# A change to a kernel

A Trainium2 kernel in raw Bass. Each change is traced through the code before it is run; then its result is given, and at the end why.

## The inputs

From the reference program:

~~~python
kernel_name = 'mk_vit_tower_d1_tok_img768_r4_1b4a77'
~~~

The reference program's inputs, by name, type and shape:

~~~text
x: float32 [32, 3, 96, 96]
L0_tok_W_repr: float32 [5, 3]
L0_tok_b_repr: float32 [5]
L0_tok_W_proj: float32 [5, 192, 256]
L0_tok_b_proj: float32 [5, 192]
L0_attn_W_qkv: float32 [2304, 192]
L0_attn_W_out: float32 [192, 768]
L0_ffn_gate_w: float32 [192, 8]
L0_ffn_gate_b: float32 [8]
L0_ffn_w1: float32 [8, 192, 768]
L0_ffn_b1: float32 [8, 768]
L0_ffn_w2: float32 [8, 768, 192]
L0_ffn_b2: float32 [8, 192]
~~~

## The kernel

This version passes the check below. Parts that the changes do not touch are left out, as marked.

~~~python
from contextlib import ExitStack
import numpy as np
import concourse.bass as bass
from concourse import mybir
ALU = mybir.AluOpType
ACT = mybir.ActivationFunctionType
AX = mybir.AxisListType
F32 = mybir.dt.float32
F32R = mybir.dt.float32r
BF16 = mybir.dt.bfloat16
U32 = mybir.dt.uint32
I32 = mybir.dt.int32
IMAGES, CHANNELS, SIDE, PATCH = 32, 3, 96, 16
GRID = SIDE // PATCH
PER_IMAGE = GRID * GRID
TOKENS = IMAGES * PER_IMAGE
REPR, D = 5, 192
HEADS, DH = 12, 64
HD = HEADS * DH
EXPERTS, FF = 8, 768
P = 128
NB = 4
BT = TOKENS // NB
TT = 96
NT = BT // TT
KX = CHANNELS * PATCH * PATCH // P
DA, DB = 128, 64
PAIRS = HEADS // 2
GROUPS = [(0, 108), (108, 108), (216, 72)]
GMAX = 108
HQ = 4
UNITS = [(q, g) for q in range(HEADS // HQ) for g in range(len(GROUPS))]
NU = len(UNITS)
# ... lines 34 to 37 left out
SLOT = 128
FFT = (TOKENS + EXPERTS * (SLOT - 1)) // SLOT
FCH = FF // P
SPARE_ROW = TOKENS
# ... lines 42 to 47 stand in the diff
    order = []
    for s in range(2 * len(GROUPS)):
# ... lines 50 to 59 left out
        order += [("gt", 0), ("gt", 1), ("gt", 2), ("lg",), ("rk",)]
    return order
# ... lines 62 to 68 stand in the diff
def product(key, b, opening=False):
    if opening:
        n, blocks = OPENING.index(key), 0
    elif isinstance(b, int) and b == NB - 1:
        n, blocks = len(OPENING) + FINAL.index(key), b
    else:
        n, blocks = len(OPENING) + MIDDLE.index(key), b
    return n % len(ACC), n // len(ACC) + blocks * (len(MIDDLE) // len(ACC))
def build(nc, xT, w_proj, w_repr, b_repr, b_proj, w_qkv, w_out, gate_w, gate_b, w1, b1, w2, b2, out):
    table = nc.dram_tensor("token_table", [TOKENS + 1, 2 * D], F32, kind="Internal").ap()
    perm = nc.dram_tensor("expert_lists", [LISTS + SPARE_SLOTS, 1], U32, kind="Internal").ap()
# ... lines 80 to 108 stand in the diff
        before = sb("before", [TT, TT], BF16)
        all1 = sb("all1", [TT, TT], BF16)
        minus_half = sb("minus_half", [TT, 1])
        iota_i = sb("iota_i", [TT, 16], I32)
        iota = sb("iota", [TT, 16])
        tok_i = sb("tok_i", [TT, NT], I32)
        tok_f = sb("tok_f", [TT, NT])
        xb = sb("xb", [P, KX, BT])
        h = sb("h", [TT, NT, D])
# ... lines 118 to 130 stand in the diff
        share = sb("share", [GMAX, 3, HQ])
        rows = sb("rows", [TT, NT, 2 * D])
        xn = rows[:, :, D:2 * D]
        xn2A = sb("xn2A", [DA, BT])
        xn2B = sb("xn2B", [DB + 1, BT])
# ... lines 136 to 160 left out
        tile_expert = sb("tile_expert", [1, FFT], I32)
        tile_row = sb("tile_row", [1, FFT], I32)
        ids = sb("ids", [SLOT, FFT], U32)
        zeros = sb("zeros", [1, 2 * D])
# ... lines 165 to 172 stand in the diff
        hid = [qTf[:, 0:FF], qTf[:, FF:2 * FF]]
        hidT = [kTf[:, 0:FF], kTf[:, FF:2 * FF]]
        b2s = kTf[:, 2 * FF:2 * FF + EXPERTS * D].rearrange("p (e d) -> p e d", e=EXPERTS)
        res = [oTf[:, i * D:(i + 1) * D] for i in range(4)]
# ... lines 177 to 187 stand in the diff
        free = [sem(f"acc_free{i}") for i in ACC]
        sc_full, sc_free = sem("sc_full"), sem("sc_free")
        tr_full, tr_free = sem("tr_full"), sem("tr_free")
        av_full, av_free = sem("av_full"), sem("av_free")
        top_ready = sem("top_ready")
        exp_ready = sem("exp_ready")
        probs_ready = sem("probs_ready")
# ... lines 195 to 200 stand in the diff
        place_ready = sem("place_ready")
        rows_sent = sem("rows_sent")
        lists_sent = sem("lists_sent")
# ... lines 204 to 216 stand in the diff
        yo_free = sem("yo_free")
        out_sent = [sem(f"out_sent{i}") for i in range(4)]
        def acc(bank):
            return psum[:, ACC[bank], :]
# ... lines 221 to 223 left out
        def all_taken(eng, keys, b, opening=False, following=None):
            last = {}
# ... lines 226 to 230 left out
        def complete(eng, slot):
            bank, before_it = slot
            eng.wait_ge(full[bank], before_it + 1)
        def passed(name, eng):
            eng.sem_inc(waited[name], 1)
        def unit(u):
            q, g = UNITS[u]
            return (q, g) + GROUPS[g]
        block = ctx.enter_context(nc.Block())
# ... lines 240 to 253 stand in the diff
            sp.dma_start(gwB[DB:DB + 1, :], gate_b).then_inc(wo_here, 16)
            sp.wait_ge(consts_ready, 1)
            sp.dma_start(perm.rearrange("(p c) o -> p (c o)", c=PERM_COLS), spare[:, :]).then_inc(inits_out, 16)
            sp.dma_start(table[SPARE_ROW:SPARE_ROW + 1, :], zeros[:, :]).then_inc(inits_out, 16)
            def body(b, last):
                if not last:
                    sp.wait_ge(xn_ready, NT * b + NT)
                    sp.dma_start(xb[:, :, :], xT[b + 1]).then_inc(x_here, 16)
                sp.wait_ge(rows_ready, NT * b + NT + 1)
                sp.dma_start(table[bass.ds(b * BT, BT), :].rearrange("(t p) d -> p t d", p=TT),
                             rows[:, :, :]).then_inc(rows_sent, 16)
            with sp.Fori(0, NB - 1) as b:
# ... lines 266 to 271 stand in the diff
            sp.wait_ge(tiles_ready, 1)
            for j in range(FFT):
                row = sp.value_load(tile_row[0:1, j:j + 1], min_val=0, max_val=LISTS)
                sp.dma_start(ids[:, j:j + 1], perm[bass.ds(row, SLOT), :]).then_inc(ids_here[j], 16)
        @block.tensor
        def _(pe):
# ... lines 278 to 281 left out
            def tokens(t, slot):
                dst = into(slot)
                for k in range(KX):
                    mm = pe.matmul(dst[0:TT, 0:D], xb[:, k, t * TT:(t + 1) * TT], weff[:, k // 2, k % 2, :],
                                   start=(k == 0), stop=(k == KX - 1))
                mm.then_inc(full[slot[0]], 1)
            def turn_xn(t, slot, ready, src, col):
                dst = into(slot)
                pe.wait_ge(*ready)
                pe.transpose(dst[0:DA, 0:TT], src[:, t, col:col + DA], ident[0:TT, 0:TT])
                pe.transpose(dst[0:DB, TT:2 * TT], src[:, t, col + DA:col + D],
                             ident[0:TT, 0:TT]).then_inc(full[slot[0]], 1)
            def split_product(dst, parts):
                for i, (lhsT, rhs) in enumerate(parts):
                    mm = pe.matmul(dst, lhsT, rhs, start=(i == 0), stop=(i == len(parts) - 1))
                return mm
            def heads(which, c, slot):
                dst = into(slot)
                col = (0 if which == "q" else HD) + c * P
# ... lines 301 to 307 stand in the diff
                col = 2 * HD + f * (HD // 2)
# ... lines 309 to 315 stand in the diff
                for i in range(2):
                    c = 2 * q + i
                    mm = pe.matmul(psum[0:n, SC_BANK, 2 * i * n:2 * (i + 1) * n].rearrange("p (i n) -> p i n", i=2), qT[:, c, t0:t0 + n],
                                   kT[:, c, :, t0:t0 + n], start=True, stop=True)
                mm.then_inc(sc_full, 1)
            def turn_probs(u, b):
                q, g, t0, n = unit(u)
                pe.wait_ge(probs_ready, NU * b + u + 1)
                pe.wait_ge(tr_free, NU * b + u + 1)
                for i in range(HQ):
                    mm = pe.transpose(psum[0:n, TR_BANK, i * n:(i + 1) * n], probs[0:n, u % 3, i * n:(i + 1) * n],
                                      ident[0:n, 0:n])
                mm.then_inc(tr_full, 1)
            def attend(u, b):
                q, g, t0, n = unit(u)
                pe.wait_ge(tr_free, NU * b + u + 2)
                pe.wait_ge(av_free, NU * b + u + 1)
                for i in range(2):
                    c = 2 * q + i
                    mm = pe.matmul(psum[:, AV_BANK, 2 * i * n:2 * (i + 1) * n], v[0:n, g, c * P:(c + 1) * P],
                                   probsT[0:n, u % 3, 2 * i * n:2 * (i + 1) * n], start=True, stop=True)
                mm.then_inc(av_full, 1)
            def project(t, slot, b):
                dst = into(slot)
                pe.wait_ge(av_free, NU * b + NU + 1)
                for c in range(PAIRS):
                    mm = pe.matmul(dst[0:TT, 0:D], oT[:, c, t * TT:(t + 1) * TT], wo[:, c, :],
                                   start=(c == 0), stop=(c == PAIRS - 1))
                mm.then_inc(full[slot[0]], 1)
            def gate(b):
                slot = product(("lg",), b)
                all_taken(pe, [("gt", t) for t in range(NT)], b, following=slot)
                dst = into(slot)
                for t in range(NT):
                    pe.matmul(dst[0:TT, t * EXPERTS:(t + 1) * EXPERTS], xn2A[:, t * TT:(t + 1) * TT], gwA[:, :],
                              start=True, stop=False)
                    mm = pe.matmul(dst[0:TT, t * EXPERTS:(t + 1) * EXPERTS], xn2B[:, t * TT:(t + 1) * TT], gwB[:, :],
                                   start=False, stop=True)
                mm.then_inc(full[slot[0]], 1)
            def ranks(b):
                slot = product(("rk",), b)
                dst = into(slot)
                pe.wait_ge(onehot_ready, b + 1)
                for t in range(NT):
# ... lines 360 to 363 left out
                    pe.matmul(dst[0:TT, col:col + EXPERTS], before[:, :], onehot[:, t, :], start=(t == 0), stop=True)
                col = NT * EXPERTS
                for t in range(NT):
# ... lines 367 to 383 stand in the diff
            pe.wait_ge(wq_split, 2)
            all_taken(pe, [("xt", t) for t in range(NT)], 0, opening=True)
# ... lines 386 to 391 stand in the diff
            def start_taken(b, opening):
                all_taken(pe, [(w, c) for c in range(2) for w in "qk"] +
                          [("v", g, f) for g in range(3) for f in range(2)], b, opening)
            def body(b, last):
                for s in range(NU + LAG_AV):
# ... lines 397 to 403 left out
                    elif s < 9 and not last:
                        if s == 6:
                            pe.wait_ge(x_here, 16 * b + 32)
# ... lines 407 to 442 left out
            def turn_x(r, i):
                j = r * 4 + i
                pe.wait_ge(xg_here[i % 4], r * 16 + 16 * (i // 4 + 1))
                pe.wait_ge(fx_ready, j)
                pe.transpose(psum[0:DA, 7, 0:SLOT], xg[i % 4][:, D:D + DA], ident[:, :])
                pe.transpose(psum[0:DB, 7, SLOT:2 * SLOT], xg[i % 4][:, D + DA:2 * D],
                             ident[:, :]).then_inc(fxt_full, 1)
            def up(r, i):
                j = r * 4 + i
                e = pe.value_load(tile_expert[0:1, bass.ds(j, 1)], min_val=0, max_val=EXPERTS - 1)
# ... lines 453 to 462 stand in the diff
                pe.wait_ge(hidt_ready, j + 1)
                for c in range(FCH):
                    mm = pe.transpose(psum[:, 4 + c // 4, (c % 4) * P:(c % 4 + 1) * P],
                                      hid[i % 2][:, c * P:(c + 1) * P], ident[:, :])
                mm.then_inc(hidt_full, 1)
            def down(r, i):
# ... lines 469 to 472 left out
                for c in range(FCH):
                    mm = pe.matmul(psum[:, 6, 0:D], hidT[i % 2][:, c * P:(c + 1) * P],
# ... lines 475 to 481 stand in the diff
            def four_tiles(r, last):
                for i in range(4):
                    turn_hidden(r, i)
                    if not last or i < 3:
                        up(r, i + 1)
                    if not last or i < 2:
                        turn_x(r, i + 2)
                    down(r, i)
            with pe.Fori(0, FFT // 4 - 1) as r:
                four_tiles(r, False)
            four_tiles(FFT // 4 - 1, True)
        @block.scalar
# ... lines 494 to 507 stand in the diff
            def take_k(c, slot):
                complete(act, slot)
                src = acc(slot[0])
                for i in range(2):
                    rows_ = slice(DH * i, DH * (i + 1))
                    cp = act.copy(kT[rows_, c, i, :], src[rows_, 0:BT])
# ... lines 514 to 520 stand in the diff
            def body(b, last):
                for s in range(NU + LAG_AV):
# ... lines 523 to 525 left out
                    if LAG_T <= s < NU + LAG_T:
                        u = s - LAG_T
                        q, g, t0, n = unit(u)
                        act.wait_ge(tr_full, NU * b + u + 1)
                        act.copy(probsT[0:n, u % 3, 0:HQ * n], psum[0:n, TR_BANK, 0:HQ * n]).then_inc(tr_free, 1)
                    if s >= LAG_AV:
                        u = s - LAG_AV
                        q, g, t0, n = unit(u)
                        act.wait_ge(av_full, NU * b + u + 1)
                        src = psum[:, AV_BANK, 0:HQ * n].rearrange("p (c i n) -> p c i n", c=2, i=2)
                        for i in range(2):
                            rows_ = slice(DH * i, DH * (i + 1))
                            cp = act.copy(oT[rows_, 2 * q:2 * q + 2, t0:t0 + n], src[rows_, :, i, :])
                        cp.then_inc(av_free, 1)
                    if s < NU:
                        q, g, t0, n = unit(s)
                        act.wait_ge(top_ready, NU * b + s + 1)
                        for i in range(HQ):
                            head = probs[0:n, s % 3, i * n:(i + 1) * n]
# ... lines 545 to 553 stand in the diff
                    slot = product(("gt", t), b)
                    complete(act, slot)
# ... lines 556 to 573 stand in the diff
            def own(ins):
                ins.then_inc(dve_step, 1)
                steps[0] += 1
                dve.wait_ge(dve_step, steps[1] + steps[0])
# ... lines 578 to 581 left out
            def layernorm(dst, src, kind, t, n_before):
                dve.wait_ge(ln_rstd, n_before + 1)
                return dve.tensor_scalar(dst, src, mv[:, kind, t, 0:1], rstd[:, kind, t:t + 1],
                                         ALU.subtract, ALU.mult)
            def take_tokens(t, slot, n_before):
                complete(dve, slot)
# ... lines 588 to 601 stand in the diff
                dve.tensor_copy(v[0:n, g, f * (HD // 2):(f + 1) * (HD // 2)],
                                acc(slot[0])[0:n, 0:HD // 2]).then_inc(free[slot[0]], 1)
            dve.sem_inc(sc_free, 1)
            dve.sem_inc(rows_ready, 1)
# ... lines 606 to 622 stand in the diff
                    else:
                        ins = dve.scalar_tensor_tensor(weff[:, c, :, :], wp[:, :, r, :], wr[:, s:s + 1],
# ... lines 625 to 648 stand in the diff
            before_blocks = steps[0]
            def body(b, last):
# ... lines 651 to 653 left out
                def normalise(u):
                    q, g, t0, n = unit(u)
                    dve.wait_ge(exp_ready, NU * b + u + 1)
                    own(dve.reciprocal(share[0:n, u % 3, :], total[0:n, u % 3, :]))
                    ex = probs[0:n, u % 3, 0:HQ * n].rearrange("p (h n) -> p h n", n=n)
                    dve.tensor_tensor(ex, ex, share[0:n, u % 3, :].unsqueeze(2).to_broadcast([n, HQ, n]),
                                      ALU.mult).then_inc(probs_ready, 1)
                for s in range(NU + 1):
                    if s < NU:
                        q, g, t0, n = unit(s)
                        dve.wait_ge(sc_full, NU * b + s + 1)
                        sc = probs[0:n, s % 3, 0:HQ * n].rearrange("p (h n) -> p h n", n=n)
                        dve.tensor_tensor(sc, psum[0:n, SC_BANK, 0:HQ * n].rearrange("p (h n) -> p h n", n=n),
                                          mask[0:n, 0:n].unsqueeze(1).to_broadcast([n, HQ, n]),
                                          ALU.add).then_inc(sc_free, 1)
                        dve.wait_ge(sc_free, NU * b + s + 2)
                        own(dve.tensor_reduce(top[0:n, s % 3, :], sc, AX.X, ALU.max))
                        dve.tensor_scalar(top[0:n, s % 3, :], top[0:n, s % 3, :], -LOGIT_SCALE, None,
                                          ALU.mult).then_inc(top_ready, 1)
                    if s >= 1:
                        normalise(s - 1)
                    if not last:
                        if 7 <= s:
# ... lines 677 to 679 left out
                            layernorm(xn[:, t, :], h[:, t, :], 0, t, lns + t).then_inc(xn_ready, 1)
                        if 6 <= s < 9:
                            if s == 6:
                                dve.wait_ge(hres_ready, b + 1)
# ... lines 684 to 690 stand in the diff
                    dve.wait_ge(hres_ready, NB)
                    dve.wait_ge(rows_sent, 16 * b + 16)
                for t in range(NT + 1):
                    if t < NT:
                        slot = product(("o", t), b)
                        complete(dve, slot)
                        dve.tensor_tensor(rows[:, t, 0:D], acc(slot[0])[0:TT, 0:D], hres[:, t, :],
                                          ALU.add).then_inc(free[slot[0]], 1)
# ... lines 699 to 708 left out
                dve.tensor_copy(lg[:, :, :].rearrange("p t e -> p (t e)"),
                                acc(slot[0])[0:TT, 0:NT * EXPERTS]).then_inc(free[slot[0]], 1)
                taken(dve, slot)
                passed("dve", dve)
                for t in range(NT):
                    ins = dve.max(lgmax[:, t, :], lg[:, t, :])
                own(ins)
                passed("dve", dve)
                for t in range(NT):
                    ins = dve.max_index(lgidx[:, t, :], lgmax[:, t, :], lg[:, t, :])
# ... lines 719 to 762 left out
            own(dve.tensor_tensor(grid2[:, :, :], grid2[:, :, :], grid[:, :, :], ALU.mult))
            own(dve.tensor_reduce(tr[:, :], grid2[:, :, :], AX.X, ALU.add))
            own(dve.tensor_scalar(tr2[:, :], te[:, :], float(EXPERTS), float(LISTS), ALU.is_ge, ALU.mult))
# ... lines 766 to 783 stand in the diff
                dve.tensor_copy(hidT[i % 2][:, 0:512], psum[:, 4, :])
                dve.tensor_copy(hidT[i % 2][:, 512:FF], psum[:, 5, 0:FF - 512]).then_inc(hidt_ready, 1)
            def finish(r, i):
# ... lines 787 to 790 left out
                dve.tensor_tensor(yo[i % 4], psum[:, 6, 0:D], res[i % 4], ALU.add).then_inc(y_ready, 1)
# ... lines 792 to 800 stand in the diff
            with dve.Fori(0, FFT // 4 - 1) as r:
                four_tiles(r, False)
            four_tiles(FFT // 4 - 1, True)
        @block.gpsimd
        def _(pool):
            pools = [0]
            def own(ins):
                ins.then_inc(pool_step, 1)
# ... lines 809 to 816 stand in the diff
            pool.memset(minus_half[:, :], -0.5)
            pool.memset(zeros[:, :], 0.0)
            pool.memset(spare[:, :], SPARE_ROW)
# ... lines 820 to 829 stand in the diff
            m3 = mask[:, :].rearrange("p (j n) -> p j n", n=PER_IMAGE)
            own(pool.affine_select(out=m3, in_=m3, compare_op=ALU.is_ge, fill=MASKED, base=0,
                                   pattern=[[-PER_IMAGE, images], [0, PER_IMAGE]], channel_multiplier=1))
            pool.affine_select(out=m3, in_=m3, compare_op=ALU.is_ge, fill=MASKED, base=PER_IMAGE - 1,
                               pattern=[[PER_IMAGE, images], [0, PER_IMAGE]],
                               channel_multiplier=-1).then_inc(consts_ready, 1)
            def inverse_std(kind, t, n_before, n_own):
                pool.wait_ge(ln_stats, n_before + 1)
                passed("pool", pool)
                pool.tensor_scalar(veps[:, kind, t:t + 1], mv[:, kind, t, 1:2], EPS, None,
                                   ALU.add).then_inc(pool_step, 1)
# ... lines 841 to 853 left out
            def body(b, last):
                lns = NT + b * 2 * NT
                for s in range(NU + 1):
                    if s == 2:
                        pool.wait_ge(xn_ready, NT * b + NT)
# ... lines 859 to 863 left out
                    if 6 <= s < 9 and not last:
                        inverse_std(0, s - 6, lns + s - 6, consts + lns + s - 6 + 1)
# ... lines 866 to 871 stand in the diff
            send_places(NB)
# ... lines 873 to 881 left out
            for j in range(FFT):
# ... lines 883 to 888 left out
                if j >= 2:
                    pool.wait_ge(out_sent[(j - 2) % 4], 16 * ((j - 2) // 4 + 1))
# ... lines 891 to 897 stand in the diff
    from concourse.bass_utils import run_bass_kernel_spmd
    half = PATCH // 2
    per = IMAGES // NB
    arrays = {
# ... lines 902 to 906 left out
        "b_proj": np.asarray(L0_tok_b_proj),
        "w_qkv": np.asarray(L0_attn_W_qkv).T,
# ... lines 909 to 916 stand in the diff
    nc = bacc.Bacc("TRN2", target_bir_lowering=False, num_devices=1)
    args = []
    for name in arrays:
        arrays[name] = np.ascontiguousarray(arrays[name])
        args.append(nc.dram_tensor(name, arrays[name].shape, F32, kind="ExternalInput").ap())
    args.append(nc.dram_tensor("out", [TOKENS, D], F32, kind="ExternalOutput").ap())
# ... lines 923 to 925 left out
~~~

## The check

Each version is built for the chip and then run in the instruction-level simulator with its race detector on. The run must end, and the outputs must be finite and agree with the reference within bounds. A version can fail by a data race, a semaphore race, a deadlock, NaN or inf, wrong values, a read of memory that it has not written, or a refusal by the build. The simulator fills memory that was never written with NaN and refuses most reads of bytes that still belong to an earlier tile. The race detector takes semaphore waits and drains, with what follows from them, as order. Queue order serves between TensorE's matmuls and transposes, except in the row-tile case below; on another engine it does not order a compute instruction's write after an earlier compute instruction's read, whatever the distance. It also counts as data races, when nothing orders them, two engines on one PSUM bank and 32-partition quadrant, reads included; two matmuls from different row tiles of one tiling mode into one bank and quadrant; and two Pool instructions in which different Q7 cores both read or both write the same 16 partitions, the cores being counted from each operand's start partition. A wait on an engine's compute instruction covers its earlier compute instructions. Most reads of SBUF or PSUM bytes last written under another tensor's name are refused, padding included.

## Change 1, to the kernel above

~~~diff
--- before.py
+++ after.py
@@ -42,6 +42,8 @@
 LISTS = EXPERTS * TOKENS
 SPARE_SLOTS = 3 * P
 PERM_COLS = (LISTS + SPARE_SLOTS) // P
+W1_PIECE = EXPERTS * FF // (NB - 1)
+WQ_PIECES = [slice(0, HD + HQ * DH), slice(HD + HQ * DH, 3 * HD)]
 ACC = [0, 1, 2, 3]
 SC_BANK, TR_BANK, AV_BANK = 4, 5, 6
 def per_block_products(last):
@@ -62,7 +64,7 @@
 def step_products(s):
     c = 2 * (s // 3 + 1)
     return [[("q", c), ("k", c)], [("q", c + 1)], [("k", c + 1)]][s % 3]
-OPENING = ([("bias",)] + [("tok", t) for t in range(NT)] + [("xt", t) for t in range(NT)]
+OPENING = ([("tok", t) for t in range(NT)] + [("bias",)] + [("xt", t) for t in range(NT)]
            + [("q", 0), ("k", 0), ("q", 1), ("k", 1)] + [("v", g, f) for g in range(3) for f in range(2)])
 MIDDLE, FINAL = per_block_products(False), per_block_products(True)
 assert len(MIDDLE) % len(ACC) == 0
@@ -80,29 +82,43 @@
     with ExitStack() as ctx:
         def sb(name, shape, dt=F32):
             return ctx.enter_context(nc.sbuf_tensor(name, shape, dt))
+        def sb_shared(*tensors):
+            handles = []
+            for i, (name, shape, dt) in enumerate(tensors):
+                if i < len(tensors) - 1:
+                    with nc.sbuf_tensor(name, shape, dt) as t:
+                        handles.append(t)
+                else:
+                    handles.append(sb(name, shape, dt))
+            return handles
         def sem(name):
             return ctx.enter_context(nc.semaphore(name))
         psum = ctx.enter_context(nc.psum_tensor("psum", [P, 8, 512], F32))
         wr = sb("wr", [P, REPR * CHANNELS])
         br = sb("br", [P, REPR])
         bp = sb("bp", [REPR, D])
-        weff = sb("weff", [P, CHANNELS, 2, D])
+        late = sb("late", [P, EXPERTS * FF])
+        b1s = late[:, :].rearrange("p (e f) -> p e f", e=EXPERTS)
+        v_cols, p_cols = len(GROUPS) * HD, 3 * HQ * GMAX
+        v = late[:, 0:v_cols].rearrange("p (g c) -> p g c", g=len(GROUPS))
+        probs = late[0:GMAX, v_cols:v_cols + p_cols].rearrange("p (s n) -> p s n", s=3)
+        probsT = late[0:GMAX, v_cols + p_cols:v_cols + 2 * p_cols].rearrange("p (s n) -> p s n", s=3)
+        w_first = v_cols + 2 * p_cols
+        weff = late[:, w_first:w_first + 2 * CHANNELS * D].rearrange("p (c h e) -> p c h e", c=CHANNELS, h=2)
         wb = sb("wb", [P, 2, D])
         bias = sb("bias", [TT, D])
-        wqA_hi = sb("wqA_hi", [DA, 3 * HD], F32R)
-        wqA_lo = sb("wqA_lo", [DA, 3 * HD], F32R)
-        wqB_hi = sb("wqB_hi", [2 * DB, 3 * HD], F32R)
-        wqB_lo = sb("wqB_lo", [DB, 3 * HD], F32R)
+        w2s, wq_in, wq_parts = sb_shared(("w2s", [P, EXPERTS, FCH, D], F32), ("wq_in", [P, 4, 3 * HD], F32),
+                                         ("wq_parts", [P, 4, 3 * HD], F32R))
+        wqA_hi, wqA_lo, wqB = [wq_parts[:, i, :] for i in range(3)]
+        wqA_in, wqB_in = wq_in[:, 1, :], wq_in[:, 3, :]
         wo = sb("wo", [P, PAIRS, D])
         gwA = sb("gwA", [DA, EXPERTS])
         gwB = sb("gwB", [DB + 1, EXPERTS])
-        w1A = sb("w1A", [DA, EXPERTS, FF])
-        w1B_all = sb("w1B_all", [P, EXPERTS, FF])
-        w1B = w1B_all[0:DB + 1, :, :]
-        wq_cols = 3 * HD // FF
-        rawA = w1A[:, 0:wq_cols, :].rearrange("p e f -> p (e f)")
-        rawB = w1B_all[:, 0:wq_cols, :].rearrange("p e f -> p (e f)")
-        w2s = sb("w2s", [P, EXPERTS, FCH, D])
+        w1A_hi = sb("w1A_hi", [DA, EXPERTS * FF], F32R)
+        w1A_in, w1A_lo = sb_shared(("w1A_in", [DA, EXPERTS * FF], F32), ("w1A_lo", [DA, EXPERTS * FF], F32R))
+        wp_last = w1A_in[:, 0:2 * REPR * D].rearrange("p (r h e) -> p r h e", r=REPR, h=2)
+        w1B_in, w1B = sb_shared(("w1B_in", [2 * DB, EXPERTS * FF], F32), ("w1B", [2 * DB, EXPERTS * FF], F32R))
+        w1B_part = sb("w1B_part", [2 * DB, W1_PIECE], F32R)
         ident = sb("ident", [P, P])
         ones = sb("ones", [P, TT])
         mask = sb("mask", [GMAX, GMAX])
@@ -118,13 +134,11 @@
         hres = sb("hres", [TT, NT, D])
         xn_hi = sb("xn_hi", [P, 2, BT], F32R)
         xnA_lo = sb("xnA_lo", [DA, BT], F32R)
-        xnA_hi, xnB, xnB_hi = xn_hi[:, 0, :], xn_hi[:, 1, :], xn_hi[0:DB, 1, :]
+        xnB_lo = sb("xnB_lo", [DB, BT], F32R)
+        xnA_hi, xnB = xn_hi[:, 0, :], xn_hi[:, 1, :]
         qT = sb("qT", [P, PAIRS, BT])
         kT = sb("kT", [P, PAIRS, 2, BT])
-        v = sb("v", [P, len(GROUPS), HD])
-        wp = v[:, :, :].rearrange("p g c -> p (g c)")[:, 0:2 * REPR * D].rearrange("p (h r e) -> p h r e", h=2, r=REPR)
-        probs = sb("probs", [GMAX, 3, HQ * GMAX])
-        probsT = sb("probsT", [GMAX, 3, HQ * GMAX])
+        wp = late[:, 0:2 * REPR * D].rearrange("p (h r e) -> p h r e", h=2, r=REPR)
         oT = sb("oT", [P, PAIRS, BT])
         top = sb("top", [GMAX, 3, HQ])
         total = sb("total", [GMAX, 3, HQ])
@@ -165,8 +179,8 @@
         spare = sb("spare", [P, PERM_COLS], U32)
         xbf = xb[:, :, :].rearrange("p k n -> p (k n)")
         xg = [xbf[:, i * 2 * D:(i + 1) * 2 * D] for i in range(4)]
-        fxA = [xn2A[:, 0:SLOT], xn2A[:, SLOT:2 * SLOT]]
-        fxB = [xn2B[:, 0:SLOT], xn2B[:, SLOT:2 * SLOT]]
+        fxA_hi, fxA_lo, fxB, fxB_lo = [[w[:, i * SLOT:(i + 1) * SLOT] for i in range(2)]
+                                       for w in (xnA_hi, xnA_lo, xnB, xnB_lo)]
         qTf = qT[:, :, :].rearrange("p k n -> p (k n)")
         kTf = kT[:, :, :, :].rearrange("p k i n -> p (k i n)")
         oTf = oT[:, :, :].rearrange("p k n -> p (k n)")
@@ -177,11 +191,16 @@
         yo = [oTf[:, (4 + i) * D:(5 + i) * D] for i in range(4)]
         x_here = sem("x_here")
         wp_here = sem("wp_here")
-        wq_here = sem("wq_here")
+        br_here = sem("br_here")
+        wq_here = [sem(f"wq_here{i}") for i in range(len(WQ_PIECES))]
         wq_hi_ready = sem("wq_hi_ready")
+        w1_here = sem("w1_here")
+        w1_hi_ready = sem("w1_hi_ready")
+        w1A_split, w1_split = sem("w1A_split"), sem("w1_split")
         wq_split = sem("wq_split")
         wo_here = sem("wo_here")
-        w12_here = sem("w12_here")
+        w2_here = sem("w2_here")
+        b1_here = sem("b1_here")
         b2_here = sem("b2_here")
         inits_out = sem("inits_out")
         full = [sem(f"acc_full{i}") for i in ACC]
@@ -195,6 +214,7 @@
         ln_stats = sem("ln_stats")
         ln_rstd = sem("ln_rstd")
         xn_ready = sem("xn_ready")
+        xn_hi_ready = sem("xn_hi_ready")
         rows_ready = sem("rows_ready")
         hres_ready = sem("hres_ready")
         onehot_ready = sem("onehot_ready")
@@ -204,13 +224,17 @@
         dve_step = sem("dve_step")
         pool_step = sem("pool_step")
         waited = {"dve": sem("dve_waited"), "pool": sem("pool_waited")}
+        ident_ready = sem("ident_ready")
         consts_ready = sem("consts_ready")
         weff_ready = sem("weff_ready")
+        scaled = sem("scaled")
+        wb_ready = sem("wb_ready")
+        kt_zero = sem("kt_zero")
         tiles_ready = sem("tiles_ready")
         ids_here = [sem(f"ids_here{j}") for j in range(FFT)]
         xg_here = [sem(f"xg_here{i}") for i in range(4)]
-        fxt_full, fx_ready = sem("fxt_full"), sem("fx_ready")
-        up_full, hid_ready = sem("up_full"), sem("hid_ready")
+        fxt_full, fx_hi_ready, fx_ready = sem("fxt_full"), sem("fx_hi_ready"), sem("fx_ready")
+        up_full, biased, hid_ready = sem("up_full"), sem("biased"), sem("hid_ready")
         hidt_full, hidt_ready = sem("hidt_full"), sem("hidt_ready")
         down_full, y_ready = sem("down_full"), sem("y_ready")
         res_ready = sem("res_ready")
@@ -240,14 +264,14 @@
         @block.sync
         def _(sp):
             sp.sem_inc(rows_sent, 16)
+            sp.dma_start(wr[:, :], w_repr.partition_broadcast(P)).then_inc(wp_here, 16)
             sp.dma_start(wp, w_proj).then_inc(wp_here, 16)
-            sp.dma_start(wr[:, :], w_repr.partition_broadcast(P)).then_inc(wp_here, 16)
-            sp.dma_start(br[:, :], b_repr.partition_broadcast(P)).then_inc(wp_here, 16)
-            sp.dma_start(bp[:, :], b_proj).then_inc(wp_here, 16)
             sp.dma_start(xb[:, :, :], xT[0]).then_inc(x_here, 16)
-            sp.dma_start(rawA, w_qkv[0:DA, :]).then_inc(wq_here, 16)
-            for i in range(2):
-                sp.dma_start(rawB[i * DB:(i + 1) * DB, :], w_qkv[DA:D, :]).then_inc(wq_here, 16)
+            sp.dma_start(br[:, :], b_repr.partition_broadcast(P)).then_inc(br_here, 16)
+            sp.dma_start(bp[:, :], b_proj).then_inc(br_here, 16)
+            for i, cols in enumerate(WQ_PIECES):
+                sp.dma_start(wqA_in[:, cols], w_qkv[0:DA, cols]).then_inc(wq_here[i], 16)
+                sp.dma_start(wqB_in[0:DB, cols], w_qkv[DA:D, cols]).then_inc(wq_here[i], 16)
             sp.dma_start(wo[:, :, :], w_out).then_inc(wo_here, 16)
             sp.dma_start(gwA[:, :], gate_w[0:DA, :]).then_inc(wo_here, 16)
             sp.dma_start(gwB[0:DB, :], gate_w[DA:D, :]).then_inc(wo_here, 16)
@@ -266,6 +290,9 @@
                 body(b, False)
             sp.wait_ge(sc_full, NU * NB)
             sp.dma_start(b2s, b2.partition_broadcast(P)).then_inc(b2_here, 16)
+            sp.dma_start(w2s[:, :, :, :], w2).then_inc(w2_here, 16)
+            sp.wait_ge(av_full, NU * NB)
+            sp.dma_start(b1s, b1.partition_broadcast(P)).then_inc(b1_here, 16)
             body(NB - 1, True)
             sp.wait_ge(rows_sent, 16 * NB + 16)
             sp.wait_ge(lists_sent, 16 * NT * (NB + 1))
@@ -301,7 +328,7 @@
                 cs = slice(col, col + P)
                 split_product(dst[:, 0:BT], [
                     (wqA_hi[:, cs], xnA_hi), (wqA_hi[:, cs], xnA_lo[:, :]), (wqA_lo[:, cs], xnA_hi),
-                    (wqB_hi[:, cs], xnB), (wqB_lo[:, cs], xnB_hi)]).then_inc(full[slot[0]], 1)
+                    (wqB[:, cs], xnB), (wqB[0:DB, cs], xnB_lo[:, :])]).then_inc(full[slot[0]], 1)
             def values(g, f, slot):
                 dst = into(slot)
                 t0, n = GROUPS[g]
@@ -309,7 +336,7 @@
                 ts, cs = slice(t0, t0 + n), slice(col, col + HD // 2)
                 split_product(dst[0:n, 0:HD // 2], [
                     (xnA_hi[:, ts], wqA_hi[:, cs]), (xnA_lo[:, ts], wqA_hi[:, cs]), (xnA_hi[:, ts], wqA_lo[:, cs]),
-                    (xnB[:, ts], wqB_hi[:, cs]), (xnB_hi[:, ts], wqB_lo[:, cs])]).then_inc(full[slot[0]], 1)
+                    (xnB[:, ts], wqB[:, cs]), (xnB_lo[:, ts], wqB[0:DB, cs])]).then_inc(full[slot[0]], 1)
             def scores(u, b):
                 q, g, t0, n = unit(u)
                 pe.wait_ge(sc_free, NU * b + u + 1)
@@ -367,17 +394,18 @@
                     mm = pe.matmul(dst[0:TT, col:col + EXPERTS], all1[:, :], onehot[:, t, :],
                                    start=(t == 0), stop=(t == NT - 1))
                 mm.then_inc(full[slot[0]], 1)
-            pe.wait_ge(consts_ready, 1)
-            pe.wait_ge(weff_ready, 1)
+            pe.wait_ge(x_here, 16)
+            pe.wait_ge(weff_ready, 2)
+            for t in range(NT):
+                tokens(t, product(("tok", t), 0, opening=True))
+            pe.wait_ge(ident_ready, 1)
+            pe.wait_ge(br_here, 32)
+            pe.wait_ge(wb_ready, 1)
             slot = product(("bias",), 0, opening=True)
             dst = into(slot)
             pe.matmul(dst[0:TT, 0:D], ones[:, :], wb[:, 0, :], start=True, stop=False)
             pe.matmul(dst[0:TT, 0:D], ones[:, :], wb[:, 1, :], start=False, stop=False)
             pe.matmul(dst[0:TT, 0:D], ones[0:REPR, :], bp[:, :], start=False, stop=True).then_inc(full[slot[0]], 1)
-            pe.wait_ge(x_here, 16)
-            pe.wait_ge(weff_ready, 2)
-            for t in range(NT):
-                tokens(t, product(("tok", t), 0, opening=True))
             for t in range(NT):
                 turn_xn(t, product(("xt", t), 0, opening=True), (xn_ready, t + 1), xn, 0)
             pe.wait_ge(wq_hi_ready, 2)
@@ -386,6 +414,8 @@
             for c in range(2):
                 heads("q", c, product(("q", c), 0, opening=True))
                 heads("k", c, product(("k", c), 0, opening=True))
+            pe.wait_ge(wq_hi_ready, 4)
+            pe.wait_ge(wq_split, 4)
             for g in range(3):
                 for f in range(2):
                     values(g, f, product(("v", g, f), 0, opening=True))
@@ -453,10 +483,11 @@
                 pe.wait_ge(fx_ready, j + 1)
                 p2 = i % 2
                 for lo, hi in ((0, 512), (512, FF)):
-                    dst = psum[:, 2 * p2 + lo // 512, 0:hi - lo]
-                    pe.matmul(dst, fxA[p2], w1A[:, bass.ds(e, 1), lo:hi], start=True, stop=False)
-                    mm = pe.matmul(dst, fxB[p2], w1B[:, bass.ds(e, 1), lo:hi], start=False, stop=True)
-                mm.then_inc(up_full, 1)
+                    wA, wA_lo, wB = [w.rearrange("p (e f) -> p e f", e=EXPERTS)[:, bass.ds(e, 1), lo:hi]
+                                     for w in (w1A_hi[:, :], w1A_lo[:, :], w1B[:, :])]
+                    split_product(psum[:, 2 * p2 + lo // 512, 0:hi - lo], [
+                        (fxA_hi[p2], wA), (fxA_lo[p2], wA), (fxA_hi[p2], wA_lo),
+                        (fxB[p2], wB), (fxB_lo[p2], wB[0:DB])]).then_inc(up_full, 1)
             def turn_hidden(r, i):
                 j = r * 4 + i
                 pe.wait_ge(hid_ready, j + 1)
@@ -475,7 +506,8 @@
                                    w2s[:, bass.ds(e, 1), c, :], start=(c == 0), stop=(c == FCH - 1))
                 mm.then_inc(down_full, 1)
             pe.wait_ge(tiles_ready, 1)
-            pe.wait_ge(w12_here, 16 * 4)
+            pe.wait_ge(w1_split, NB)
+            pe.wait_ge(w2_here, 16)
             turn_x(0, 0)
             up(0, 0)
             turn_x(0, 1)
@@ -494,14 +526,31 @@
         def _(act):
             act.sem_inc(tr_free, 1)
             act.sem_inc(av_free, 1)
-            act.wait_ge(wq_here, 48)
-            act.copy(wqA_hi[:, :], rawA).then_inc(wq_hi_ready, 1)
-            act.copy(wqB_hi[:, :], rawB).then_inc(wq_hi_ready, 1)
-            act.wait_ge(wq_split, 2)
-            act.dma_start(w1A[:, :, :], w1[0:DA, :, :]).then_inc(w12_here, 16)
-            act.dma_start(w1B[0:DB, :, :], w1[DA:D, :, :]).then_inc(w12_here, 16)
-            act.dma_start(w1B[DB:DB + 1, :, :], b1).then_inc(w12_here, 16)
-            act.dma_start(w2s[:, :, :, :], w2).then_inc(w12_here, 16)
+            act.wait_ge(wp_here, 32)
+            for r in range(REPR):
+                s = (r + 1) * CHANNELS - 1
+                act.activation(wp_last[:, r, :, :], wp[:, :, r, :], ACT.Identity, scale=wr[:, s:s + 1]).then_inc(scaled, 1)
+            for i, cols in enumerate(WQ_PIECES):
+                act.wait_ge(wq_here[i], 32)
+                act.copy(wqA_hi[:, cols], wqA_in[:, cols]).then_inc(wq_hi_ready, 1)
+                act.copy(wqB[0:DB, cols], wqB_in[0:DB, cols]).then_inc(wq_hi_ready, 1)
+            act.wait_ge(weff_ready, 2)
+            act.dma_start(w1A_in[:, :], w1[0:DA, :]).then_inc(w1_here, 16)
+            for i in range(2):
+                act.dma_start(w1B_in[i * DB:(i + 1) * DB, :], w1[DA:D, :]).then_inc(w1_here, 16)
+            def take_xn_hi(t, slot):
+                complete(act, slot)
+                ts, src = slice(t * TT, (t + 1) * TT), acc(slot[0])
+                act.copy(xnA_hi[:, ts], src[:, 0:TT])
+                for i in range(2):
+                    cp = act.copy(xnB[i * DB:(i + 1) * DB, ts], src[0:DB, TT:2 * TT])
+                cp.then_inc(xn_hi_ready, 1)
+            def round_w1(b):
+                cols = bass.ds(b * W1_PIECE, W1_PIECE)
+                act.wait_ge(w1_split, b + 1)
+                act.copy(w1B_part[DB:2 * DB, :], w1B_in[DB:2 * DB, cols])
+                act.copy(w1B[0:DB, cols], w1B_in[0:DB, cols])
+                act.copy(w1A_hi[:, cols], w1A_in[:, cols]).then_inc(w1_hi_ready, 1)
             def take_q(c, slot):
                 complete(act, slot)
                 act.copy(qT[:, c, :], acc(slot[0])[:, 0:BT]).then_inc(free[slot[0]], 1)
@@ -514,7 +563,9 @@
                 cp.then_inc(free[slot[0]], 1)
             def take(w, c, slot):
                 (take_q if w == "q" else take_k)(c, slot)
-            act.wait_ge(consts_ready, 1)
+            for t in range(NT):
+                take_xn_hi(t, product(("xt", t), 0, opening=True))
+            act.wait_ge(kt_zero, 1)
             for c in range(2):
                 for w in "qk":
                     take(w, c, product((w, c), 0, opening=True))
@@ -545,9 +596,13 @@
                             ex = act.activation(head, head, ACT.Exp, bias=top[0:n, s % 3, i:i + 1],
                                                 scale=LOGIT_SCALE, accum_out=total[0:n, s % 3, i:i + 1])
                         ex.then_inc(exp_ready, 1)
+                    if s == 9 and not last:
+                        for t in range(NT):
+                            take_xn_hi(t, product(("xt", t), b))
                     if s >= 10 and not last:
                         take("qk"[s - 10], 0, product(("qk"[s - 10], 0), b))
                 if not last:
+                    round_w1(b)
                     take("q", 1, product(("q", 1), b))
                     take("k", 1, product(("k", 1), b))
                 for t in range(NT):
@@ -556,18 +611,35 @@
                     act.copy(xn2A[:, t * TT:(t + 1) * TT], acc(slot[0])[:, 0:TT])
                     act.copy(xn2B[0:DB, t * TT:(t + 1) * TT],
                              acc(slot[0])[0:DB, TT:2 * TT]).then_inc(free[slot[0]], 1)
+            act.wait_ge(w1_here, 48)
             with act.Fori(0, NB - 1) as b:
                 body(b, False)
             body(NB - 1, True)
+            def round_x(r, i):
+                j = r * 4 + i
+                act.wait_ge(fxt_full, j + 1)
+                act.copy(fxA_hi[i % 2], psum[0:DA, 7, 0:SLOT])
+                for k in range(2):
+                    cp = act.copy(fxB[i % 2][k * DB:(k + 1) * DB, :], psum[0:DB, 7, SLOT:2 * SLOT])
+                cp.then_inc(fx_hi_ready, 1)
             def gelu(r, i):
                 j = r * 4 + i
-                act.wait_ge(up_full, j + 1)
-                p2 = i % 2
-                act.activation(hid[p2][:, 0:512], psum[:, 2 * p2, :], ACT.Gelu)
-                act.activation(hid[p2][:, 512:FF], psum[:, 2 * p2 + 1, 0:FF - 512], ACT.Gelu).then_inc(hid_ready, 1)
-            with act.Fori(0, FFT // 4) as r:
+                for k, (lo, hi) in enumerate(((0, 512), (512, FF))):
+                    act.wait_ge(biased, 2 * j + k + 1)
+                    ge = act.activation(hid[i % 2][:, lo:hi], hid[i % 2][:, lo:hi], ACT.Gelu)
+                ge.then_inc(hid_ready, 1)
+            round_x(0, 0)
+            round_x(0, 1)
+            gelu(0, 0)
+            def four_tiles(r, last):
                 for i in range(4):
-                    gelu(r, i)
+                    if not last or i < 3:
+                        gelu(r, i + 1)
+                    if not last or i < 2:
+                        round_x(r, i + 2)
+            with act.Fori(0, FFT // 4 - 1) as r:
+                four_tiles(r, False)
+            four_tiles(FFT // 4 - 1, True)
         @block.vector
         def _(dve):
             steps = [0, 0]
@@ -588,14 +660,19 @@
                 dve.tensor_tensor(h[:, t, :], acc(slot[0])[0:TT, 0:D], bias[:, :], ALU.add).then_inc(free[slot[0]], 1)
                 taken(dve, slot)
                 layernorm_stats(h[:, t, :], 0, t, n_before)
-            def take_xnT(t, slot):
-                complete(dve, slot)
+            def take_xn_lo(t, slot, n_before):
+                dve.wait_ge(xn_hi_ready, n_before + 1)
                 ts, src = slice(t * TT, (t + 1) * TT), acc(slot[0])
-                dve.tensor_copy(xnA_hi[:, ts], src[:, 0:TT])
-                own(dve.tensor_copy(xnB_hi[:, ts], src[0:DB, TT:2 * TT]))
                 dve.tensor_tensor(xnA_lo[:, ts], src[:, 0:TT], xnA_hi[:, ts], ALU.subtract)
-                dve.tensor_tensor(xnB[DB:2 * DB, ts], src[0:DB, TT:2 * TT], xnB_hi[:, ts],
+                dve.tensor_tensor(xnB_lo[:, ts], src[0:DB, TT:2 * TT], xnB[0:DB, ts],
                                   ALU.subtract).then_inc(free[slot[0]], 1)
+            def split_wq(i):
+                cols = WQ_PIECES[i]
+                dve.wait_ge(wq_hi_ready, 2 * i + 1)
+                dve.tensor_tensor(wqA_lo[:, cols], wqA_in[:, cols], wqA_hi[:, cols], ALU.subtract).then_inc(wq_split, 1)
+                dve.wait_ge(wq_hi_ready, 2 * i + 2)
+                dve.tensor_tensor(wqB[DB:2 * DB, cols], wqB_in[0:DB, cols], wqB[0:DB, cols],
+                                  ALU.subtract).then_inc(wq_split, 1)
             def take_v(g, f, slot):
                 t0, n = GROUPS[g]
                 complete(dve, slot)
@@ -606,17 +683,10 @@
             dve.sem_inc(hidt_ready, 1)
             dve.sem_inc(y_ready, 1)
             dve.memset(xn2B[DB:DB + 1, :], 1.0)
-            dve.wait_ge(wp_here, 64)
+            dve.memset(kT[:, :, :, :], 0.0).then_inc(kt_zero, 1)
+            dve.wait_ge(wp_here, 32)
             for r in range(REPR):
-                if r == 0:
-                    ins = dve.tensor_scalar(wb[:, :, :], wp[:, :, r, :], br[:, r:r + 1], None, ALU.mult)
-                else:
-                    ins = dve.scalar_tensor_tensor(wb[:, :, :], wp[:, :, r, :], br[:, r:r + 1], wb[:, :, :],
-                                                   ALU.mult, ALU.add)
-                own(ins)
-            dve.engine_nop().then_inc(weff_ready, 1)
-            for r in range(REPR):
-                for c in range(CHANNELS):
+                for c in range(CHANNELS - 1):
                     s = r * CHANNELS + c
                     if r == 0:
                         ins = dve.tensor_scalar(weff[:, c, :, :], wp[:, :, r, :], wr[:, s:s + 1], None, ALU.mult)
@@ -625,24 +695,31 @@
                                                        weff[:, c, :, :], ALU.mult, ALU.add)
                 own(ins)
             dve.engine_nop().then_inc(weff_ready, 1)
+            dve.wait_ge(br_here, 32)
+            for r in range(REPR):
+                if r == 0:
+                    ins = dve.tensor_scalar(wb[:, :, :], wp[:, :, r, :], br[:, r:r + 1], None, ALU.mult)
+                else:
+                    ins = dve.scalar_tensor_tensor(wb[:, :, :], wp[:, :, r, :], br[:, r:r + 1], wb[:, :, :],
+                                                   ALU.mult, ALU.add)
+                own(ins)
+            dve.engine_nop().then_inc(wb_ready, 1)
+            split_wq(0)
             slot = product(("bias",), 0, opening=True)
             complete(dve, slot)
             dve.tensor_copy(bias[:, :], acc(slot[0])[0:TT, 0:D]).then_inc(free[slot[0]], 1)
             taken(dve, slot)
             for t in range(NT):
                 take_tokens(t, product(("tok", t), 0, opening=True), t)
+            for t in range(NT):
+                layernorm(xn[:, t, :], h[:, t, :], 0, t, t).then_inc(xn_ready, 1)
+            for t in range(NT):
+                take_xn_lo(t, product(("xt", t), 0, opening=True), t)
+            split_wq(1)
             dve.wait_ge(consts_ready, 1)
             own(dve.tensor_copy(iota[:, :], iota_i[:, :]))
             dve.tensor_scalar(filled[:, :], iota[:, 0:EXPERTS], float(TOKENS), None, ALU.mult)
             own(dve.tensor_copy(tok_f[:, :], tok_i[:, :]))
-            for t in range(NT):
-                layernorm(xn[:, t, :], h[:, t, :], 0, t, t).then_inc(xn_ready, 1)
-            dve.wait_ge(wq_hi_ready, 1)
-            dve.tensor_tensor(wqA_lo[:, :], rawA, wqA_hi[:, :], ALU.subtract).then_inc(wq_split, 1)
-            dve.wait_ge(wq_hi_ready, 2)
-            dve.tensor_tensor(wqB_lo[:, :], rawB[0:DB, :], wqB_hi[0:DB, :], ALU.subtract).then_inc(wq_split, 1)
-            for t in range(NT):
-                take_xnT(t, product(("xt", t), 0, opening=True))
             for g in range(3):
                 for f in range(2):
                     take_v(g, f, product(("v", g, f), 0, opening=True))
@@ -684,7 +761,7 @@
                             take_tokens(s - 6, product(("tok", s - 6), b), lns + s - 6)
                         if s == 9:
                             for t in range(NT):
-                                take_xnT(t, product(("xt", t), b))
+                                take_xn_lo(t, product(("xt", t), b), NT * b + NT + t)
                 if last:
                     lns -= NT
                 if last:
@@ -766,18 +843,25 @@
             own(dve.tensor_tensor(tr[:, :], tr[:, :], tr2[:, :], ALU.add))
             own(dve.tensor_scalar(te7[:, :], te[:, :], float(EXPERTS - 1), None, ALU.min))
             dve.tensor_copy(tile_row[:, :], tr[:, :])
-            dve.memset(fxB[0][DB:DB + 1, :], 1.0)
-            dve.memset(fxB[1][DB:DB + 1, :], 1.0)
             dve.tensor_copy(tile_expert[:, :], te7[:, :]).then_inc(tiles_ready, 1)
             dve.wait_ge(tiles_ready, 1)
             def take_x(r, i):
                 j = r * 4 + i
                 e = dve.value_load(tile_expert[0:1, bass.ds(j, 1)], min_val=0, max_val=EXPERTS - 1)
-                dve.wait_ge(fxt_full, j + 1)
-                dve.tensor_copy(fxA[i % 2], psum[0:DA, 7, 0:SLOT])
-                dve.tensor_copy(fxB[i % 2][0:DB, :], psum[0:DB, 7, SLOT:2 * SLOT]).then_inc(fx_ready, 1)
+                dve.wait_ge(fx_hi_ready, j + 1)
+                dve.tensor_tensor(fxA_lo[i % 2], psum[0:DA, 7, 0:SLOT], fxA_hi[i % 2], ALU.subtract)
+                dve.tensor_tensor(fxB_lo[i % 2], psum[0:DB, 7, SLOT:2 * SLOT], fxB[i % 2][0:DB, :],
+                                  ALU.subtract).then_inc(fx_ready, 1)
                 dve.tensor_tensor(res[i % 4], xg[i % 4][:, 0:D], b2s[:, bass.ds(e, 1), :].rearrange("p o d -> p (o d)"),
                                   ALU.add).then_inc(res_ready, 1)
+            def add_b1(r, i):
+                j = r * 4 + i
+                e = dve.value_load(tile_expert[0:1, bass.ds(j, 1)], min_val=0, max_val=EXPERTS - 1)
+                for k, (lo, hi) in enumerate(((0, 512), (512, FF))):
+                    dve.wait_ge(up_full, 2 * j + k + 1)
+                    dve.tensor_tensor(hid[i % 2][:, lo:hi], psum[:, 2 * (i % 2) + k, 0:hi - lo],
+                                      b1s[:, bass.ds(e, 1), lo:hi].rearrange("p o f -> p (o f)"),
+                                      ALU.add).then_inc(biased, 1)
             def take_hidden(r, i):
                 j = r * 4 + i
                 dve.wait_ge(hidt_full, j + 1)
@@ -792,9 +876,13 @@
             dve.wait_ge(b2_here, 16)
             take_x(0, 0)
             take_x(0, 1)
+            dve.wait_ge(b1_here, 16)
+            add_b1(0, 0)
             def four_tiles(r, last):
                 for i in range(4):
                     take_hidden(r, i)
+                    if not last or i < 3:
+                        add_b1(r, i + 1)
                     if not last or i < 2:
                         take_x(r, i + 2)
                     finish(r, i)
@@ -809,8 +897,11 @@
                 pools[0] += 1
                 pool.wait_ge(pool_step, pools[0])
             pool.sem_inc(yo_free, 4)
+            pool.sem_inc(w1_split, 1)
             pool.memset(ones[:, :], 1.0)
-            pool.memset(ident[:, :], 0.0)
+            own(pool.memset(ident[:, :], 0.0))
+            pool.affine_select(out=ident[:, :], in_=ident[:, :], compare_op=ALU.not_equal, fill=1.0, base=0,
+                               pattern=[[-1, P]], channel_multiplier=1).then_inc(ident_ready, 1)
             pool.memset(mask[:, :], 0.0)
             pool.memset(before[:, :], 1.0)
             pool.memset(all1[:, :], 1.0)
@@ -820,10 +911,12 @@
             pool.iota(iota_i[:, :], pattern=[[1, 16]], base=0, channel_multiplier=0)
             pool.iota(place_i[:, :], pattern=[[TT, NT]], base=LISTS, channel_multiplier=1)
             pool.memset(tok_id[:, :], SPARE_ROW).then_inc(place_ready, 1)
-            pool.iota(tok_i[:, :], pattern=[[TT, NT]], base=0, channel_multiplier=1)
-            own(pool.memset(kT[:, :, :, :], 0.0))
-            pool.affine_select(out=ident[:, :], in_=ident[:, :], compare_op=ALU.not_equal, fill=1.0, base=0,
-                               pattern=[[-1, P]], channel_multiplier=1)
+            own(pool.iota(tok_i[:, :], pattern=[[TT, NT]], base=0, channel_multiplier=1))
+            for r in range(1, REPR):
+                pool.wait_ge(scaled, r + 1)
+                own(pool.tensor_tensor(weff[:, CHANNELS - 1, :, :], wp_last[:, 0, :, :] if r == 1 else
+                                       weff[:, CHANNELS - 1, :, :], wp_last[:, r, :, :], ALU.add))
+            pool.engine_nop().then_inc(weff_ready, 1)
             pool.affine_select(out=before[:, :], in_=before[:, :], compare_op=ALU.is_gt, fill=0.0, base=0,
                                pattern=[[1, TT]], channel_multiplier=-1)
             images = GMAX // PER_IMAGE
@@ -866,6 +959,16 @@
                 after = lns + (0 if last else NT)
                 for t in range(NT):
                     inverse_std(1, t, after + t, consts + after + t + 1)
+                if not last:
+                    split_w1(b)
+            def split_w1(b):
+                cols = bass.ds(b * W1_PIECE, W1_PIECE)
+                pool.wait_ge(w1_hi_ready, b + 1)
+                pool.tensor_tensor(w1A_lo[:, cols], w1A_in[:, cols], w1A_hi[:, cols],
+                                   ALU.subtract).then_inc(w1A_split, 1)
+                pool.wait_ge(w1A_split, b + 1)
+                pool.tensor_tensor(w1B[DB:2 * DB, cols], w1B_in[DB:2 * DB, cols], w1B_part[DB:2 * DB, :],
+                                   ALU.subtract).then_inc(w1_split, 1)
             with pool.Fori(0, NB - 1) as b:
                 body(b, False)
             body(NB - 1, True)
@@ -891,7 +994,7 @@
                     pool.sem_inc(yo_free, 1)
             for j in (FFT - 2, FFT - 1):
                 pool.wait_ge(out_sent[j % 4], 16 * (j // 4 + 1))
-OWN_PER_BLOCK = 2 * NU + 3 * NT + 2 + 1 + 1 + 3
+OWN_PER_BLOCK = 2 * NU + 2 * NT + 2 + 1 + 1 + 3
 def kernel(x, L0_tok_W_repr, L0_tok_b_repr, L0_tok_W_proj, L0_tok_b_proj, L0_attn_W_qkv, L0_attn_W_out,
            L0_ffn_gate_w, L0_ffn_gate_b, L0_ffn_w1, L0_ffn_b1, L0_ffn_w2, L0_ffn_b2):
     from concourse import bacc
@@ -909,8 +1012,8 @@
         "w_out": np.asarray(L0_attn_W_out).T.reshape(PAIRS, P, D).transpose(1, 0, 2),
         "gate_w": np.asarray(L0_ffn_gate_w),
         "gate_b": np.asarray(L0_ffn_gate_b).reshape(1, EXPERTS),
-        "w1": np.asarray(L0_ffn_w1).transpose(1, 0, 2),
-        "b1": np.asarray(L0_ffn_b1).reshape(1, EXPERTS, FF),
+        "w1": np.asarray(L0_ffn_w1).transpose(1, 0, 2).reshape(D, EXPERTS * FF),
+        "b1": np.asarray(L0_ffn_b1),
         "w2": np.asarray(L0_ffn_w2).reshape(EXPERTS, FCH, P, D).transpose(2, 0, 1, 3),
         "b2": np.asarray(L0_ffn_b2),
     }
~~~

### Trace

1. The hunks in order.
   - Constants: `W1_PIECE` = 6144/3 = 2048; `WQ_PIECES` = 0:1024 and 1024:2304.
   - `OPENING` puts the tokens ahead of the bias.
   - Allocation: `late` holds v, probs, probsT, weff, wp, b1s; `sb_shared` overlays w2s/wq_in/wq_parts, w1A_in/w1A_lo, w1B_in/w1B; xnB_lo and the fx views are new.
   - New semaphores.
   - sp: DMA order, then w2 and b1.
   - PE: the products, opening waits, split up-projection.
   - act: scaled weights, rounding of wq, xn, w1 and x, in-place gelu.
   - dve: lo halves, weff for c<2, kT memset, `add_b1`.
   - pool: early ident, weff for c=2, `split_w1`.
   - `OWN_PER_BLOCK` falls by NT; host shapes change.

2. Does `late` overlap itself? v takes 0:2304, probs to 3600, probsT to 4896, weff to 6048, within 6144. wp takes 0:1920, under v. The first `take_v` follows PE, which waited `weff_ready` 2. Pool gives its increment only after `scaled` 5, so act's reads of wp are over, and dve's own reads are waited by `own`. b1s lands after `av_full` NU*NB. The token matmuls, the turns and the attends all precede that on PE. Closed. Removed tensors exceed new ones, so space shrinks.

3. Are overlaid names read under the right name? wqA_in is slot 1, where wqA_lo is written in place from it; each piece is read once before that. wqB is slot 2 and wqB_in slot 3. w1A_lo replaces w1A_in per 2048 columns. w1B[0:64] replaces w1B_in[0:64]; rows 64:128 are still w1B_in when Pool reads them. w2s is loaded after `sc_full` NU*NB, beyond the last heads on PE's ordered queue, and read after `w2_here`. wp_last lies in w1A_in, and its overwriting DMA waits `weff_ready` 2. Each read finds its own name.

4. Is the opening ordered? Tokens use banks 0, 1, 2 and bias bank 3; xt starts again at bank 0, as counted before. PE drops `consts_ready`, but `ident_ready` covers `ones`, earlier on Pool; `before` and `all1` are reached through `onehot_ready`, after dve's `consts_ready`. Heads c=0,1 need q columns 0:256 and k columns 768:1024, all inside piece 0; values wait for four halves. dve's `split_wq(0)` waits only on act, whose piece copies wait only on DMA. No cycle appears.

5. Are the xn splits right? wqB rows 0:64 are hi and 64:128 lo, while xnB holds hi in both halves, giving hi·hi + lo·hi; xnB_lo adds hi·lo. `take_xn_lo` waits `xn_hi_ready` 3b+3+t+1, so act and dve take the bank in turn, and dve alone frees it. Act overwrites xnA_hi after the xt transpose, which PE completes after earlier heads. The three `own` calls removed per block match 3*NT becoming 2*NT. PE's xt position in the block is left out; no cycle can be shown from it.

6. Do the expert tiles run? FFT = 2168//128 = 16. Tile 0 gives `up_full` 1, 2, then `biased` 1, 2, then `hid_ready` 1; tile 7 waits 15 and 16; tile 15 waits 31 and 32. `add_b1(j+1)` follows `take_hidden(j)`, hence the PE read of the hid buffer being reused. `round_x(j)` waits a transpose that PE issues after `up(j-2)`. Bank 7 passes act, dve, PE through `fx_hi_ready` and `fx_ready`. The last trips drop gelu at i=3 and round_x at i≥2 on all engines. Consistent.

7. Do the w1 pieces hand over? `w1_split` starts at 1; round 0 waits 1, Pool waits `w1_hi_ready` 1, and the second subtract makes it 2. Round 2 waits 3, and the final value is 4 = NB, which PE awaits. w1B_part is rewritten only after the previous subtract. Values and counts hold.

8. How does `split_w1` sit among Pool's neighbours? Its first instruction starts at partition 0, so core 4 serves partitions 64–79. Its second starts at `DB` = 64, so by start partition core 0 serves 64–79. Between them stands `pool.wait_ge(w1A_split, b + 1)`, which closes that pair. The second only does `.then_inc(w1_split, 1)`. Does Pool await that before its next computing instruction?

9. The next printed compute instruction is `inverse_std` in body b+1: `pool.wait_ge(ln_stats, n_before + 1)`, then `tensor_scalar(veps..., mv...)` over 96 partitions from 0. Core 4 reads and writes 64–79 there, where core 0 of the subtract does too. The Trainium skill's GPSIMD page says consecutive Pool instructions are no barrier between cores. Could `ln_stats` carry the order through others? It comes from dve at s=6 of body 1. dve hangs on act's exp of body 1. Act's only wait for the first subtract's result is `act.wait_ge(w1_split, b + 1)` = 2 in `round_w1(1)`, after the whole step loop of body 1. PE waits `w1_split` only after the blocks. No wait on `w1_split` for that result reaches that veps instruction. The later `pool_step` waits come after veps.

10. Middle trip: the subtract of b=1 raises `w1_split` to 3, awaited in `round_w1(2)`, again after veps of body 2. Last: the subtract of b=2 raises it to 4, and body 3 goes to `inverse_std(1, ...)`; act has no `round_w1` there. The left-out lines at s==2 are unchanged, so they cannot name the new semaphores; whether the loop's back edge drains Pool is not printed.

11. Forecast: values, counts and overlays close, leaving the unawaited second subtract before veps. Different Q7 cores both read and both write partitions 64–95 with no wait on `w1_split`, which the check counts as a data race if nothing else orders them. The doubt is an ordering at the loop edge or a laxer treatment of distant Pool instructions.

Verdict before the run: it fails with a data race (chance of passing: 42 in 100).

### Result

The version failed with a data race.

~~~text
RaceCondition: Serialization hazard (Pool instruction with Q7 core 4 reading SBUF partitions 64-79 then Pool instruction with Q7 core 0 reading SBUF partitions 64-79): the earlier instruction completes at semaphore $142 >= 48 and engine Pool has only waited for $142 >= 0 when the current instruction issues; two Q7 cores both reading, or both writing, the same 16 SBUF partitions at the same time can corrupt data and hang the Pool engine (seen on trn2 hardware). Make the Pool engine wait for the earlier instruction's completion before it issues the current one.
Earlier instruction:
I-3608 :  PL DMACopy out=[dt.uint32@expert_lists_set:[[1, 9600], [1, 1]]] in=[dt.uint32@tok_id_set+2:[[3, 96], [1, 1]], dt.uint32@place_i_set+2:[[3, 96], [1, 1]], R[Pool_last_index_3606]] queue=qPoolDynamic mode=Copy oob_is_err=True cce_op=AluOpType.bypass single_packet=False ant_dge_precooked=False  update:S[lists_sent]+=16
Current instruction:
I-3678 :  PL TensorTensor out=[dt.float32r@w1B_set:R[Pool_tmp_3683][[6144, 64], [1, 2048]]] in=[dt.float32@w1B_in_set:R[Pool_tmp_3683][[6144, 64], [1, 2048]], dt.float32r@w1B_part_set+131072:[[2048, 64], [1, 2048]]] op=AluOpType.subtract  update:S[w1_split]++1
~~~

## Trying a fix

Q7 cores count from the operand's start partition. The first line shown is the DMA of column 2: its `tok_id` and `place_i` operands start at partition 0, and by the message core 4 reads 64-79. The current instruction is the second subtract of `split_w1`, added by the change at start `DB`, so core 0 reads 64-79. `w1A_split` proves the first subtract complete, not the scatter, which completes at `lists_sent` >= 48; Pool had waited for 0. Three DMAs of 16 make 48. `sp` expects 16 * NT * (NB + 1) in all, so block b likely adds 48, reaching 48 * (b + 1) before `split_w1(b)`. Pool must await that before the subtract. Steps 8 and 9 named a different edge, subtract to `inverse_std`. The second wait has Pool await `w1_split` b + 2. Both waits keep the split on Pool.

~~~diff
--- before.py
+++ after.py
@@ -968,6 +968,8 @@
                                    ALU.subtract).then_inc(w1A_split, 1)
                 pool.wait_ge(w1A_split, b + 1)
+                pool.wait_ge(lists_sent, 16 * NT * b + 16 * NT)
                 pool.tensor_tensor(w1B[DB:2 * DB, cols], w1B_in[DB:2 * DB, cols], w1B_part[DB:2 * DB, :],
                                    ALU.subtract).then_inc(w1_split, 1)
+                pool.wait_ge(w1_split, b + 2)
             with pool.Fori(0, NB - 1) as b:
                 body(b, False)
~~~

The first wait orders all three scatters before the shifted subtract. The second, with the opening increment giving 2 after block 0 and 4 after block 2, orders the subtract before every later Pool instruction. Later increments of both semaphores follow these waits on Pool. The risk is the left-out placement of the scatters: one round later per block would deadlock, though 48 at block 0 argues against it. A hidden fault elsewhere in this large change is the larger doubt. Chance of passing: 77 in 100.

The patched version passed the check.

The pass confirms that both waits are met and that the check finds no data race; the patched version was not run on a chip. The patch cures the fault. Pool gives up running ahead of the scatters and of the second subtract. The run did not test the `w1_split` wait alone, so its need is not proven. The try guessed, and marked as likely, that each block's left-out lines send three scatters before `split_w1`; the pass fits that.

## Why change 1 failed

The deciding rule comes from the check: two Q7 cores, counted from each operand's start partition, must not both read or both write the same 16 partitions in two Pool instructions when nothing orders them. A DMA signals through its own semaphore. Before the change the printed Pool operands all started at partition 0, so the cores matched without a wait.

A chip could be harmed too: the message reports this hazard as seen on trn2 hardware. The Trainium skill's GPSIMD page gives descriptor generation to a pair of cores, so that core 4 reads 64-79 for this DMA rests on the message alone.

The trace in hindsight. The trace found the right instruction but the wrong partner. Step 8 decided it, by deriving that core 0 serves 64–79 in the second subtract.

Step 11's "leaving the unawaited second subtract before veps" names another pair than the one reported. Steps 8 and 9 looked only at the compute instruction before the subtract and the ones after it, not at Pool's DMAs.

Step 10 left the loop edge open, since nothing printed says whether it drains Pool. The runs do not settle it: the first stopped at a pair that need not cross that edge, and the patched version waits for the subtract before the edge. The veps pair was never run without that wait.

To carry over. When a Pool instruction starts at another partition than the Pool instructions around it, compare its cores with those of the earlier and the later ones that also read, or also write, the same partitions, indirect DMAs included. Where the cores differ, look for a wait that orders the pair. A wait on a compute instruction covers Pool's earlier compute instructions, but not the completion of a DMA that had not been waited for.
